# A change to a kernel

A Trainium2 kernel in raw Bass. Each change is traced through the code before it is run; then its result is given, and at the end why.

## The inputs

From the reference program:

~~~python
kernel_name = 'mk_seq_preln_d2_jaxref_r8_26b24a'
~~~

The reference program's inputs, by name, type and shape:

~~~text
L0_attn_x: float32 [2, 1024, 128]
L0_attn_ln_scale: float32 [128]
L0_attn_ln_bias: float32 [128]
L0_attn_Wq: float32 [128, 1024]
L0_attn_Wkv: float32 [128, 512]
L0_attn_qn_scale: float32 [64]
L0_attn_qn_bias: float32 [64]
L0_attn_kn_scale: float32 [64]
L0_attn_kn_bias: float32 [64]
L0_attn_Wout: float32 [1024, 128]
L0_ffn_W1: float32 [8, 128, 512]
L0_ffn_b1: float32 [8, 512]
L0_ffn_W2: float32 [8, 512, 128]
L0_ffn_b2: float32 [8, 128]
L0_ffn_Wr: float32 [128, 8]
L0_ffn_br: float32 [8]
L0_ffn_gamma: float32 [128]
L0_ffn_beta: float32 [128]
L1_attn_key_in: float32 [256, 4, 128]
L1_attn_value_in: float32 [256, 4, 128]
L1_attn_ln_g: float32 [128]
L1_attn_ln_b: float32 [128]
L1_attn_Wu: float32 [256, 128]
L1_attn_bu: float32 [256]
L1_attn_Wv: float32 [256, 128]
L1_attn_bv: float32 [256]
L1_attn_Wb: float32 [128, 128]
L1_attn_bb: float32 [128]
L1_attn_qqw: float32 [128]
L1_attn_qqb: float32 [128]
L1_attn_qkw: float32 [128]
L1_attn_qkb: float32 [128]
L1_attn_lqw: float32 [128]
L1_attn_lqb: float32 [128]
L1_attn_lkw: float32 [128]
L1_attn_lkb: float32 [128]
L1_attn_Wo: float32 [128, 256]
L1_attn_bo: float32 [128]
L1_attn_w_rel: float32 [127]
L1_ffn_w_gate: int32 [384, 128]
L1_ffn_w_up: int32 [384, 128]
L1_ffn_w_down: int32 [128, 384]
~~~

## The kernel

This version passes the check below. Parts that the changes do not touch are left out, as marked.

~~~python
from contextlib import ExitStack
import numpy as np
import concourse.bass as bass
from concourse import mybir
F32 = mybir.dt.float32
F32R = mybir.dt.float32r
I32 = mybir.dt.int32
U32 = mybir.dt.uint32
ALU = mybir.AluOpType
ACT = mybir.ActivationFunctionType
AX_X = mybir.AxisListType.X
P = 128
BATCH, SEQ, DIM = 2, 1024, 128
TILES = SEQ // P
HEADS, GROUPS, DH = 16, 4, 64
# ... lines 16 to 20 left out
EH, S = 256, 128
# ... lines 22 to 24 left out
HT = HID1 // P
# ... lines 26 to 29 left out
QB = 2 * P
# ... lines 31 to 38 left out
T = 4
CW = T * P
CHUNKS = BATCH * TILES // T
PAIRED = [0, 2, 1, 3]
LNS = 4 * CHUNKS
EARLY = TILES // T
# ... lines 45 to 55 left out
def build(nc, a, turn, out):
    with ExitStack() as ctx:
# ... lines 58 to 61 left out
        psum = ctx.enter_context(nc.psum_tensor("psum", [P, 4096], F32))
        x = sb("x", [P, BATCH, TILES, DIM])
# ... lines 64 to 66 left out
        gamma = sb("gamma", [P, DIM])
        beta = sb("beta", [P, DIM])
# ... lines 69 to 75 left out
        bo = sb("bo", [P, DIM])
# ... lines 77 to 79 left out
        ysum = sb("ysum", [P, CHUNKS])
# ... lines 81 to 84 left out
        b2s = sb("b2s", [1, BATCH, TOP, DIM])
# ... lines 86 to 89 left out
        first = first_layer(nc, a, xv, x, ident, wt, psum, sb, sem, shared)
        second = rest(nc, a, x, ident, wt, psum, sb, sem, out, shared, turn)
        block = ctx.enter_context(nc.Block())
        @block.sync
        def _(sp):
            first[0](sp)
            second[0](sp)
        @block.gpsimd
        def _(pool):
            first[1](pool)
            second[1](pool)
        @block.tensor
        def _(pe):
            second[2](pe, first[2](pe))
        @block.scalar
        def _(act):
            first[3](act)
            second[3](act)
        @block.vector
        def _(dve):
            first[4](dve)
            second[4](dve)
def up_weights(wproj):
    return wproj[:, 0:TOP * HID].rearrange("p (k f) -> p k f", f=HID)
def down_weights(wproj):
    return wproj[:, TOP * HID:2 * TOP * HID].rearrange("p (k t d) -> p k t d", t=FT, d=DIM)
def first_layer(nc, a, xv, x, ident, wt, psum, sb, sem, c):
    with ExitStack() as own:
# ... lines 118 to 124 left out
        wout = mine("wout", [P, HEADS // 2, DIM])
# ... lines 126 to 160 left out
        xn = [(spare(7), xnt[:, 1, :])[b].rearrange("p (j d) -> p j d", d=DIM) for b in range(BATCH)]
# ... lines 162 to 249 left out
        small += [(c["uvb_bias"][:, e:e + 1], column(v)) for e, v in enumerate(biases)]
        small += [(c["qk_cols"][:, n:n + 1], column(a[f"L1_attn_{v}"])) for n, v in enumerate(("qqw", "qkw", "qqb", "qkb"))]
# ... lines 252 to 274 left out
        def queries(t, m):
            at, g = place(m)
            return t[:, PAIRS * g:PAIRS * (g + 1), at * QB:(at + 1) * QB]
        def sync_part(sp):
            for h in range(2):
                sp.dma_start(x[:, 0, h * T:(h + 1) * T], xv[0][:, h * T:(h + 1) * T]).then_inc(x_in[0], 16)
            sp.dma_start(wproj[:, K_AT:K_AT + KV], a["L0_attn_Wkv"][:, 0:KV]).then_inc(wkv_in, 16)
            sp.dma_start(wproj[:, V_AT:V_AT + KV], a["L0_attn_Wkv"][:, KV:2 * KV]).then_inc(wkv_in, 16)
            sp.dma_start(wproj[:, Q_AT:Q_AT + INNER], a["L0_attn_Wq"]).then_inc(wq_in, 16)
            sp.dma_start(x[:, 1], xv[1]).then_inc(x_in[1], 16)
            sp.dma_start(raw[:, 0:2 * P].rearrange("p (t d) -> p t d", t=2), a["L1_attn_Wu"].rearrange("(t p) d -> p t d", p=P)).then_inc(r_in, 16)
            sp.dma_start(raw[:, 2 * P:4 * P].rearrange("p (t d) -> p t d", t=2), a["L1_attn_Wv"].rearrange("(t p) d -> p t d", p=P)).then_inc(r_in, 16)
            sp.dma_start(raw[:, 4 * P:5 * P], a["L1_attn_Wb"]).then_inc(r_in, 16)
            sp.dma_start(raw[:, W_O * P:W_GATE * P], a["L1_attn_Wo"]).then_inc(r_in, 16)
            sp.dma_start(rawi[:, 0:HID1].rearrange("p (t d) -> p t d", t=HT), a["L1_ffn_w_gate"].rearrange("(t p) d -> p t d", p=P)).then_inc(r_in, 16)
            sp.dma_start(rawi[:, HID1:2 * HID1].rearrange("p (t d) -> p t d", t=HT), a["L1_ffn_w_up"].rearrange("(t p) d -> p t d", p=P)).then_inc(r_in, 16)
            sp.dma_start(rawi[:, 2 * HID1:3 * HID1], a["L1_ffn_w_down"]).then_inc(r_in, 16)
            sp.dma_start(wout[:, :, :], a["L0_attn_Wout"].rearrange("(h p) d -> p h d", p=P)).then_inc(wout_in, 16)
            for dst, src in small:
                sp.dma_start(dst, src).then_inc(shared_in, 16)
            for b in range(BATCH):
                for m in range(SLOTS):
                    n = SLOTS * b + m
                    at, g = place(m)
                    sp.wait_ge(ql_made, TILES * b + 2 * at + 2)
                    for pair in range(4):
                        t, hp = divmod(pair, PAIRS)
                        sp.wait_ge(max_made, 4 * n + pair + 1)
                        for h in range(2):
                            sp.dma_start(ql[h * DH:h * DH + 1, PAIRS * g + hp, at * QB + t * P:at * QB + (t + 1) * P].bitcast(F32),
                                         nmx[n % 2][:, pair, h:h + 1], allow_slow_non_contiguous=True).then_inc(max_placed[n % 2], 16)
            sp.wait_ge(chosen0_made, 1)
            es = [sp.value_load(chosen[0:1, 0, k:k + 1], min_val=0, max_val=EXPERTS - 1) for k in range(TOP)]
            for k, e in enumerate(es):
                sp.dma_start(up_weights(wproj)[:, k, :], a["L0_ffn_W1"][bass.ds(e, 1), :, :].rearrange("e d f -> d (e f)")).then_inc(c["up_in"][0], 16)
            for k, e in enumerate(es):
                sp.dma_start(c["b1s"][:, 0, k, :], a["L0_ffn_b1"][bass.ds(e, 1), :].rearrange("e (t f) -> f (e t)", f=P), allow_slow_non_contiguous=True).then_inc(c["b1_in"][0], 16)
            for k, e in enumerate(es):
                sp.dma_start(down_weights(wproj)[:, k, :, :], a["L0_ffn_W2"][bass.ds(e, 1), :, :].rearrange("e (t f) d -> f (e t) d", f=P)).then_inc(c["down_in"][0], 16)
                sp.dma_start(c["b2s"][:, 0, k, :], a["L0_ffn_b2"][bass.ds(e, 1), :]).then_inc(c["down_in"][0], 16)
        def gpsimd_part(pool):
# ... lines 316 to 385 left out
            for b in range(BATCH):
# ... lines 387 to 392 left out
                for m in range(SLOTS):
                    n = SLOTS * b + m
                    to = acc[n % 2]
                    for u in range(1, ADDED + 1):
# ... lines 397 to 402 left out
                        pool.tensor_tensor(to, pt[0] if u == 1 else to, pt[u], ALU.add)\
                            .then_inc(pool_added, 1 if m < SLOTS - 1 or u < ADDED else 2)
                    if m < SLOTS - 1:
                        pool.wait_ge(pool_added, ADDS * n + ADDED)
                        pool.wait_ge(tail_made, 2 * (n + 1 - b))
                        pool.tensor_tensor(to, to, tail, ALU.add).then_inc(pool_added, 1)
# ... lines 409 to 414 left out
        def tensor_part(pe):
# ... lines 416 to 423 left out
            def project(b, j, to, first):
                return pe.matmul(to, xnt[:, b, j * P:(j + 1) * P], wproj[:, first:first + to.shape[1]], start=True, stop=True)
            def keys_values(b, s):
# ... lines 427 to 435 left out
                for first, to in zip((K_AT, V_AT), kv_at(b, s)):
                    for j in range(2):
                        last = project(b, 2 * s + j, to[:, j * KV:(j + 1) * KV], first)
                    last.then_inc(k_projected, 1)
            def turn_keys(b, s):
# ... lines 441 to 449 left out
                for g in range(GROUPS):
                    for j in range(2):
                        at = g * QB + j * P
                        last = pe.transpose(k_turn_at[:, at:at + P], kn[s % 2][:, j * GROUPS + g, :, :].rearrange("p t d -> p (t d)"), ident[:, :])
# ... lines 454 to 494 left out
            def unit_scores(n, k):
                b, m = divmod(n, SLOTS)
                at, g = place(m)
                pair, half = divmod(k, 2)
# ... lines 499 to 503 left out
                if k == 0 and g == 0:
                    pe.wait_ge(qh_made, TILES * b + 2 * at + 2)
                if n or k:
                    pe.wait_ge(part_made, 8 * n + k)
                for h in range(2):
                    last = pe.matmul(scores[:, h * 512:(h + 1) * 512],
                                     qh[rows(h), PAIRS * g + hp, at * QB + t * P:at * QB + (t + 1) * P],
                                     kh[rows(h), g, half * 512:(half + 1) * 512], start=True, stop=True)
                last.then_inc(scored, 1)
            def tile_scores(n, kt):
# ... lines 514 to 524 left out
                for k, (key, query) in enumerate(((kh, qh), (kh, ql), (kl, qh))):
# ... lines 526 to 542 left out
            def add_up(n):
# ... lines 544 to 548 left out
                for k, term in enumerate(terms):
# ... lines 550 to 555 left out
            def project_out(n):
# ... lines 557 to 559 left out
                for t in range(2):
                    for hp in range(PAIRS):
                        for s in range(2):
                            at = hp * QB + t * P + s * DH
                            last = pe.matmul(sums_of(n)[rows(s), t * P:(t + 1) * P], ot[:, at:at + DH], wout[:, PAIRS * g + hp, :],
# ... lines 565 to 674 left out
        def scalar_part(act):
            for k, name in enumerate(("qn_scale", "qn_bias", "kn_scale", "kn_bias")):
# ... lines 677 to 874 left out
        def vector_part(dve):
# ... lines 876 to 945 left out
            def low_keys(b, s):
                n = STEPS * b + s
                dve.wait_ge(kh_made, n + 1)
                at = slice(s * QB, (s + 1) * QB)
                dve.tensor_tensor(kl[:, :, at], k_turn_at.rearrange("p (g q) -> p g q", g=GROUPS), kh[:, :, at].bitcast(F32), ALU.subtract)\
# ... lines 951 to 957 left out
            def low_queries(b, j):
                n = TILES * b + j
                dve.wait_ge(qh_made, n + 1)
                at = slice(j * P, (j + 1) * P)
                dve.scalar_tensor_tensor(out=ql[:, :, at], in0=q_turn_at.rearrange("p (h q) -> p h q", q=P), scalar=q_bias[:, 0:1],
                                         in1=qh[:, :, at].bitcast(F32), op0=ALU.add, op1=ALU.subtract).then_inc(ql_made, 1)
            def largest(n, k):
                pair, half = divmod(k, 2)
                to = part[:, pair % 2, :, :]
                dve.wait_ge(scored, 8 * n + k + 1)
                dve.tensor_reduce(to[:, half, :], scores.rearrange("p (h k) -> p h k", h=2), AX_X, ALU.max, negate=True)\
                   .then_inc(part_made, 1)
                if half:
# ... lines 971 to 975 left out
                    dve.tensor_reduce(nmx[n % 2][:, pair, :], to.rearrange("p f h -> p h f"), AX_X, ALU.min).then_inc(max_made, 1)
# ... lines 977 to 1019 left out
            def add(n):
                b, m = divmod(n, SLOTS)
                at = x[:, b, 2 * place(m)[0]:2 * place(m)[0] + 2, :]
# ... lines 1023 to 1025 left out
                dve.tensor_tensor(at, at, sums_of(n)[:, 0:QB].rearrange("p (t d) -> p t d", d=DIM), ALU.subtract).then_inc(x_added, 1)
# ... lines 1027 to 1144 left out
def rest(nc, a, x, ident, wt, psum, sb, sem, out, c, turn):
    gamma, beta, bo, ones, br, wr = c["gamma"], c["beta"], c["bo"], c["ones_square"], c["br"], c["wr"]
    with ExitStack() as own:
# ... lines 1148 to 1150 left out
        xb = mine("xb", [P, CHUNKS, T, DIM])
# ... lines 1152 to 1154 left out
        minus = mine("minus", [P, CHUNKS, T])
        half_power = mine("half_power", [P, 2 * T])
        base_e = mine("base_e", [1, EXPERTS])
        y1 = mine("y1", [P, CHUNKS - EARLY, T, DIM])
        yb = mine("yb", [P, T, DIM])
        turned1 = mine("turned_rows", [P, CHUNKS - EARLY, CW])
# ... lines 1161 to 1164 left out
        w2s = [down_weights(c["wproj"]), mine("w2s", [P, TOP, FT, DIM])]
        b1s, b2s = c["b1s"], c["b2s"]
        b2w = mine("b2w", [1, BATCH, 2, DIM])
        uvb = mine("uvb", [P, CHUNKS, UVB // P, CW])
# ... lines 1169 to 1173 left out
        hid1 = [hid[i][:, HT:2 * HT, :] for i in range(2)]
# ... lines 1175 to 1177 left out
        inv_made = sem("inv_made")
# ... lines 1179 to 1200 left out
        uvb_made = sem("uvb_made")
        silu_made = sem("silu_made")
        heads_made = sem("heads_made")
        turned_q = sem("turned_q")
        prod_made = sem("prod_made")
        dots_made = sem("dots_made")
        kern_made = sem("kern_made")
        vu_made = [sem(f"vu_made{h}") for h in range(2)]
        gau_made = sem("gau_made")
        gau_taken = sem("gau_taken")
        pair_made = sem("pair_made")
        gate_made = sem("gate_made")
        up_taken = sem("up_taken")
        down_made = sem("down_made")
        x_final = sem("x_final")
        turn_in = sem("turn_in")
        stored = sem("stored")
        UP = TOP * FT
        IN = UVB // P
        ROWS_1 = CHUNKS - EARLY
        ROWS_2 = ROWS_1 + CHUNKS
        def batch_half(ch):
            return ch // 2, ch % 2
        def xc(ch):
            b, h = batch_half(ch)
            return x[:, b, T * h:T * (h + 1), :]
        def rows_of(ch):
            return c["xnt"][:, 1, ch * CW:(ch + 1) * CW].rearrange("p (t d) -> p t d", d=DIM) if ch < EARLY else y1[:, ch - EARLY, :, :]
        def turned(ch):
            return c["xnt"][:, 0, ch * CW:(ch + 1) * CW] if ch < EARLY else turned1[:, ch - EARLY, :]
        def wide(m):
            return psum[:, (m % 4) * CW:(m % 4 + 1) * CW]
        def by_token(m):
            return psum[:, (4 + m % 2) * CW:(5 + m % 2) * CW]
        def aside(b):
            return other(0) if b else by_token(0)
        def gau_at(h, n):
            m = 3 * h + n
            return wide(FIRST_OUT + m) if m < 4 else by_token(m)
        def other(m):
            return psum[:, (6 + m % 2) * CW:(7 + m % 2) * CW]
        FIRST_IN = CHUNKS * UP
        FIRST_OUT = FIRST_IN + CHUNKS * IN
        FIRST_PAIR = FIRST_OUT + 4
        def wait_wide(pe, m):
            m -= 4
            if m < 0:
                return
            if m < FIRST_IN:
                pe.wait_ge(gelu_made, m + 1)
            elif m < FIRST_OUT:
                pe.wait_ge(silu_made, m - FIRST_IN + 1)
            elif m < FIRST_PAIR:
                pe.wait_ge(gau_taken, m - FIRST_OUT + 1)
            else:
                pe.wait_ge(up_taken, (m - FIRST_PAIR) // 2 + 1)
        def wait_by_token(pe, m):
            if m >= 2:
                pe.wait_ge(token_out, m - 1)
        OTHER = ([("rows", n) for n in range(ROWS_2)]
                 + [("turned_q", 0), ("dots", 0), ("turned_q", 1), ("dots", 1)]
                 + [("rows", n) for n in range(ROWS_2, ROWS_2 + CHUNKS)])
        def wait_other(pe, m):
            if m < 2:
                return
            kind, n = OTHER[m - 2]
            if kind == "rows":
                pe.wait_ge(rows_kept, n + 1)
            elif kind == "turned_q":
                pe.wait_ge(prod_made, 3 * n + 3)
            else:
                pe.wait_ge(kern_made, n + 1)
        def sync_part(sp):
            sp.wait_ge(chosen_made, 1)
            es = [sp.value_load(chosen[0:1, 1, k:k + 1], min_val=0, max_val=EXPERTS - 1) for k in range(TOP)]
            for k, e in enumerate(es):
                sp.dma_start(w1s[1][:, k, :], a["L0_ffn_W1"][bass.ds(e, 1), :, :].rearrange("e d f -> d (e f)")).then_inc(up_in[1], 16)
            for k, e in enumerate(es):
                sp.dma_start(b1s[:, 1, k, :], a["L0_ffn_b1"][bass.ds(e, 1), :].rearrange("e (t f) -> f (e t)", f=P), allow_slow_non_contiguous=True).then_inc(b1_in[1], 16)
            for k, e in enumerate(es):
# ... lines 1281 to 1291 stand in the diff
            pool.wait_ge(pool_step, 2)
            roots = [0]
            wanted = [0]
            def root(k, which=0, first=True):
                wanted[0] += first
                roots[0] += 1
                pool.wait_ge(var_made, wanted[0])
                pool.tensor_tensor(inv[:, k, which, :], inv[:, k, which, :], half_power[:, 0:T], ALU.pow).then_inc(inv_made, 1)
            def shortcut(ch):
# ... lines 1301 to 1307 stand in the diff
                pool.tensor_scalar(minus[:, ch, :], minus[:, ch, :], -1.0, 0.0, ALU.mult, ALU.add).then_inc(pool_step, 1)
                pool.wait_ge(pool_step, 2 + 4 * ch + 3)
                for t in range(T):
                    last = pool.tensor_scalar(yb[:, t, :], xc(ch)[:, t, :], inv[:, k, 0, t:t + 1], minus[:, ch, t:t + 1], ALU.mult, ALU.add)
                last.then_inc(pool_step, 1)
                pool.wait_ge(pool_step, 2 + 4 * ch + 4)
                pool.tensor_tensor(xb[:, ch, :, :], xb[:, ch, :, :], yb[:, :, :], ALU.add).then_inc(short_made, 1)
            for ch in range(EARLY):
                pool.tensor_tensor(xb[:, ch, :, :], xc(ch), over_mid(beta[:, :], T), ALU.add).then_inc(beta_added, 1)
            for k in range(EARLY, CHUNKS):
                root(k)
            pool.wait_ge(shifted, 1)
            pool.tensor_tensor(router[:, 1, 2, :], base_e[:, :], router[:, 1, 1, :], ALU.pow).then_inc(exp_made, 1)
            pool.wait_ge(shifted, 2)
            pool.tensor_tensor(router[:, 1, 6, 0:1], base_e[:, 0:1], router[:, 1, 5, 0:1], ALU.pow).then_inc(exp_w, 1)
# ... lines 1323 to 1333 stand in the diff
            root(3 * CHUNKS + 3)
        def tensor_part(pe, project_out):
            others = [0]
            def next_other():
                wait_other(pe, others[0])
                others[0] += 1
                return other(others[0] - 1)
            def turn(n, ch):
                pe.wait_ge(rows_made, n + 1)
                at = next_other()
                for t in range(T):
                    last = pe.transpose(at[:, t * P:(t + 1) * P], rows_of(ch)[:, t, :], ident[:, :])
                last.then_inc(rows_turned, 1)
            def ffn_up(ch, first=0, end=UP):
                b = ch // 2
                if ch % 2 == 0 and first == 0:
                    pe.wait_ge(up_in[b], 16 * TOP)
                for n in range(first, end):
                    m = ch * UP + n
                    wait_wide(pe, m)
                    pe.matmul(wide(m), w1s[b][:, n // FT, (n % FT) * P:(n % FT + 1) * P], turned(ch),
                              start=True, stop=True).then_inc(hid_made, 1)
            def ffn_down(ch):
                b = ch // 2
                pe.wait_ge(gelu_made, (ch + 1) * UP)
                pe.wait_ge(w2_scaled, b + 1)
                wait_by_token(pe, ch)
                for t in range(T):
                    o = by_token(ch)[:, t * P:(t + 1) * P]
                    for n in range(UP):
                        last = pe.matmul(o, hid[ch % 2][:, n, t * P:(t + 1) * P], w2s[b][:, n // FT, n % FT, :],
                                         start=(n == 0), stop=(n == UP - 1))
                last.then_inc(ffn_made, 1)
            def gau_in(n, ch):
                pe.wait_ge(rows_kept, ROWS_1 + n + 1)
                for e in range(IN):
                    m = FIRST_IN + n * IN + e
                    wait_wide(pe, m)
                    pe.matmul(wide(m), wt[:, e * P:(e + 1) * P], turned(ch), start=True, stop=True).then_inc(uvb_made, 1)
            def turn_position(h):
                pe.wait_ge(heads_made, h + 1)
                pe.wait_ge(turn_in, 16)
                pe.matmul(next_other(), turn_q[:, :], heads[:, 1, 0, :], start=True, stop=True).then_inc(turned_q, 1)
            def gau_dots(h):
                at = next_other()
                for i, n in enumerate((0, 2, 1)):
                    pe.wait_ge(prod_made, 3 * h + i + 1)
                    for t in range(T):
                        last = pe.matmul(at[:, n * T + t:n * T + t + 1], prod[:, n, t * P:(t + 1) * P], ones[:, 0:1], start=True, stop=True)
                last.then_inc(dots_made, 1)
            def gau_out(h, n):
                m = 3 * h + n
                if m < 4:
                    wait_wide(pe, FIRST_OUT + m)
                else:
                    pe.wait_ge(token_out, m - 1)
                pe.wait_ge(vu_made[h], n + 1)
                for t in range(T):
                    for e in range(2):
                        last = pe.matmul(gau_at(h, n)[:, t * P:(t + 1) * P], vu[:, h, n, e, t * P:(t + 1) * P],
                                         wt[:, (W_O + e) * P:(W_O + e + 1) * P], start=(e == 0), stop=(e == 1))
                last.then_inc(gau_made, 1)
            def gate_up(n):
                pe.wait_ge(rows_kept, ROWS_2 + n + 1)
                for k in range(HT):
                    for s, w in enumerate((W_GATE, W_UP)):
                        m = FIRST_PAIR + 2 * (n * HT + k) + s
                        wait_wide(pe, m)
                        last = pe.matmul(wide(m), wt[:, (w + k) * P:(w + k + 1) * P], turned(PAIRED[n]), start=True, stop=True)
                    last.then_inc(pair_made, 1)
            def down(n):
                pe.wait_ge(up_taken, (n + 1) * HT)
                if n < 2:
                    pe.wait_ge(gau_taken, 5 + n)
# ... lines 1408 to 1415 stand in the diff
                pe.wait_ge(rows_kept, ROWS_1)
                for h in range(2):
                    last = pe.matmul(aside(1)[0:1, 0:EXPERTS], ysum[:, 2 + h:3 + h], wr[:, :], start=(h == 0), stop=(h == 1))
                last.then_inc(logits_made, 1)
            def spread(b):
                if b:
                    pe.wait_ge(wv_made, 1)
                pe.matmul(aside(b)[:, P:P + TOP], ones[0:1, :], wv[:, b, 0:TOP], start=True, stop=True).then_inc(wb_spread, 1)
            def spread_bias(b):
                pe.wait_ge(w2_scaled, b + 1)
                pe.matmul(aside(b)[:, 2 * P:3 * P], ones[0:1, :], b2w[:, b, 1, :], start=True, stop=True).then_inc(b2_spread, 1)
            ffn_up(0, 0, 3)
            project_out(BATCH * SLOTS - 1)
            ffn_up(0, 3, UP)
            spread(0)
            ffn_up(1, 0, 2)
            turn(0, 2)
            turn(1, 3)
            ffn_up(1, 2, 4)
            logits()
            spread_bias(0)
            ffn_up(1, 4, UP)
            pe.wait_ge(b2_added, 2)
            ffn_down(0)
            spread(1)
            ffn_down(1)
            spread_bias(1)
            ffn_up(2)
            ffn_up(3)
            ffn_down(2)
            pe.wait_ge(b2_added, CHUNKS)
            turn(ROWS_1, 0)
            turn(ROWS_1 + 1, 1)
            ffn_down(3)
            gau_in(0, 0)
            turn(ROWS_1 + 2, 2)
            gau_in(1, 1)
            gau_in(2, 2)
            turn(ROWS_1 + 3, 3)
            gau_in(3, 3)
            turn_position(0)
            gau_out(0, 0)
            gau_dots(0)
            gau_out(0, 1)
            gau_out(0, 2)
            turn_position(1)
            gau_out(1, 0)
            gau_dots(1)
            gau_out(1, 1)
            gau_out(1, 2)
            turn(ROWS_2, PAIRED[0])
            turn(ROWS_2 + 1, PAIRED[1])
            gate_up(0)
            gate_up(1)
            down(0)
            turn(ROWS_2 + 2, PAIRED[2])
            turn(ROWS_2 + 3, PAIRED[3])
            gate_up(2)
            down(1)
            gate_up(3)
            down(2)
            down(3)
        def scalar_part(act):
            def keep(n, ch, scale=None, bias=None, total=None):
                act.wait_ge(rows_turned, n + 1)
                at = other(OTHER.index(("rows", n)))
                if scale is None:
                    act.activation(turned(ch), at, ACT.Copy, **({} if total is None else dict(accum_out=total))).then_inc(rows_kept, 1)
                else:
                    act.activation(turned(ch), at, ACT.Identity, bias=bias, scale=scale).then_inc(rows_kept, 1)
            def gelu(ch, first=0, end=UP):
                b = ch // 2
                for n in range(first, end):
                    m = ch * UP + n
                    act.wait_ge(hid_made, m + 1)
                    if n == 0:
                        act.wait_ge(b1_in[b], 16 * TOP)
                        if ch >= 2:
                            act.wait_ge(ffn_made, ch - 1)
                    act.activation(hid[ch % 2][:, n, :], wide(m), ACT.Gelu, bias=b1s[:, b, n // FT, n % FT:n % FT + 1]).then_inc(gelu_made, 1)
# ... lines 1496 to 1510 left out
                    act.wait_ge(pair_made, n * HT + k + 1)
                    if n >= 2:
                        act.wait_ge(up_taken, (n - 2) * HT + k + 1)
                    act.activation(gate[n % 2][:, k, :], wide(FIRST_PAIR + 2 * (n * HT + k)), ACT.Silu).then_inc(gate_made, 1)
            gelu(0)
            gelu(1, 0, 2)
            keep(0, 2, total=ysum[:, 2:3])
            keep(1, 3, total=ysum[:, 3:4])
            gelu(1, 2, UP)
            for ch in range(2, CHUNKS):
                gelu(ch)
            keep(ROWS_1, 0, c["lng"][:, 0:1], c["lnb"][:, 0:1])
            keep(ROWS_1 + 1, 1, c["lng"][:, 0:1], c["lnb"][:, 0:1])
            silu(0, 0)
            keep(ROWS_1 + 2, 2, c["lng"][:, 0:1], c["lnb"][:, 0:1])
            silu(1, 1)
            silu(2, 2)
            keep(ROWS_1 + 3, 3, c["lng"][:, 0:1], c["lnb"][:, 0:1])
            gau_heads(0)
            silu(3, 3)
            gau_heads(1)
            keep(ROWS_2, PAIRED[0])
            keep(ROWS_2 + 1, PAIRED[1])
            gates(0)
            gates(1)
            keep(ROWS_2 + 2, PAIRED[2])
            keep(ROWS_2 + 3, PAIRED[3])
            gates(2)
            gates(3)
        def vector_part(dve):
            steps = [0]
            def link(ins):
                steps[0] += 1
                ins.then_inc(step, 1)
                dve.wait_ge(step, steps[0])
            def moments(k, rows, eps, outer=0.0):
                for t in range(T):
                    last = dve.bn_stats(stats[:, k, t, :], rows[:, t, :])
                link(last)
                for t in range(T):
                    last = dve.bn_aggr(mv[:, k, t, :], stats[:, k, t, :])
                link(last)
                last = dve.tensor_scalar(inv[:, k, 0, :], mv[:, k, :, 1], eps, None, ALU.add)
                if outer:
                    last = dve.tensor_scalar(inv[:, k, 1, :], mv[:, k, :, 1], 1.0 + outer, outer * eps, ALU.mult, ALU.add)
                last.then_inc(var_made, 1)
            def normalise(k, rows, ch, which=0):
                dve.wait_ge(inv_made, k + 1 - EARLY if k < CHUNKS else k + CHUNKS + 1 - EARLY)
                for t in range(T):
                    last = dve.tensor_scalar(rows_of(ch)[:, t, :], rows[:, t, :], mv[:, k, t, 0:1], inv[:, k, which, t:t + 1], ALU.subtract, ALU.mult)
                last.then_inc(rows_made, 1)
            def route():
                b = 1
                r = router[:, b, :, :]
                dve.wait_ge(logits_made, 1)
                link(dve.scalar_tensor_tensor(out=r[:, 0, :], in0=aside(b)[0:1, 0:EXPERTS], scalar=1.0 / SEQ, in1=br[:, :],
                                              op0=ALU.mult, op1=ALU.add))
                link(dve.tensor_reduce(wv[:, b, 3:4], r[:, 0, :], AX_X, ALU.max))
                dve.tensor_scalar(r[:, 1, :], r[:, 0, :], wv[:, b, 3:4], None, ALU.subtract).then_inc(shifted, 1)
                add_bias(0)
                dve.wait_ge(exp_made, 1)
                link(dve.tensor_reduce(wv[:, b, 2:3], r[:, 2, :], AX_X, ALU.add))
                link(dve.reciprocal(wv[:, b, 2:3], wv[:, b, 2:3]))
                link(dve.tensor_scalar(r[:, 3, :], r[:, 2, :], wv[:, b, 2:3], None, ALU.mult))
                link(dve.max(r[:, 4, :], r[:, 3, :]))
                dve.max_index(chosen[:, b, :], r[:, 4, :], r[:, 3, :]).then_inc(chosen_made, 1)
                dve.tensor_tensor(r[:, 5, 0:1], r[:, 4, 1:2], r[:, 4, 0:1], ALU.subtract).then_inc(shifted, 1)
                add_bias(1)
                dve.wait_ge(exp_w, 1)
                link(dve.tensor_scalar(r[:, 6, 1:2], r[:, 6, 0:1], 1.0, None, ALU.add))
                link(dve.reciprocal(wv[:, b, 0:1], r[:, 6, 1:2]))
                dve.tensor_tensor(wv[:, b, 1:2], wv[:, b, 0:1], r[:, 6, 0:1], ALU.mult).then_inc(wv_made, 1)
            def weigh(b):
                dve.wait_ge(wb_spread, b + 1)
                link(dve.tensor_copy(wb[:, b, :], aside(b)[:, P:P + TOP]))
                dve.wait_ge(down_in[b], 16 * 2 * TOP)
                if b:
                    dve.wait_ge(wv_made, 1)
                for k in range(TOP):
                    dve.tensor_scalar(w2s[b][:, k, :, :], w2s[b][:, k, :, :], wb[:, b, k:k + 1], None, ALU.mult)
# ... lines 1591 to 1597 stand in the diff
                dve.tensor_tensor(y, by_token(ch).rearrange("p (t d) -> p t d", d=DIM), y, ALU.add).then_inc(token_out, 1)
                dve.wait_ge(token_out, ch + 1)
                moments(k, y, LN_EPS)
                for t in range(T):
# ... lines 1602 to 1608 stand in the diff
                    last = dve.scalar_tensor_tensor(out=xc(ch)[:, t, :], in0=y[:, t, :], scalar=inv[:, k, 0, t:t + 1], in1=xb[:, ch, t, :],
                                                    op0=ALU.mult, op1=ALU.add)
                last.then_inc(new_x, 1)
# ... lines 1612 to 1618 stand in the diff
                last.then_inc(rows_made, 1)
            def gau_same(h):
                dve.wait_ge(heads_made, h + 1)
                if h:
                    dve.wait_ge(dots_made, 1)
                dve.tensor_tensor(prod[:, 0, :], heads[:, 0, 0, :], heads[:, 0, 1, :], ALU.mult).then_inc(prod_made, 1)
                dve.tensor_tensor(prod[:, 2, :], heads[:, 1, 0, :], heads[:, 1, 1, :], ALU.mult).then_inc(prod_made, 1)
            def gau_cross(h):
                dve.wait_ge(turned_q, h + 1)
                dve.tensor_tensor(prod[:, 1, :], other(OTHER.index(("turned_q", h))), heads[:, 0, 1, :], ALU.mult).then_inc(prod_made, 1)
            def products(h, n):
                l, m = ((0, 0), (1, 0), (1, 1))[n]
                dve.wait_ge(silu_made, (2 * l + h + 1) * IN)
                dve.tensor_tensor(vu[:, h, n, :, :], uvb[:, 2 * m + h, 2:4, :], uvb[:, 2 * l + h, 0:2, :], ALU.mult).then_inc(vu_made[h], 1)
            def gau_kernel(h):
                dve.wait_ge(dots_made, h + 1)
                dots = other(OTHER.index(("dots", h)))[:, 0:3 * T].rearrange("p (n t) -> p n t", t=T)
                link(dve.scalar_tensor_tensor(out=kern[:, h, 0, :, :], in0=dots, scalar=1.0 / CHUNK, in1=over_last(c["rel"][:, :], T),
                                              op0=ALU.mult, op1=ALU.add))
                dve.scalar_tensor_tensor(out=kern[:, h, 1, :, :], in0=kern[:, h, 0, :, :], scalar=0.0, in1=kern[:, h, 0, :, :],
                                         op0=ALU.max, op1=ALU.mult).then_inc(kern_made, 1)
            def take_gau(h, n, to, other_term):
                m = 3 * h + n
                dve.wait_ge(gau_made, m + 1)
                dve.wait_ge(kern_made, h + 1)
                for t in range(T):
                    last = dve.scalar_tensor_tensor(out=to[:, t, :], in0=gau_at(h, n)[:, t * P:(t + 1) * P], scalar=kern[:, h, 1, n, t:t + 1],
                                                    in1=other_term[:, t, :], op0=ALU.mult, op1=ALU.add)
                last.then_inc(gau_taken, 1)
            def add_gau(n):
                ch = PAIRED[n]
                l, h = batch_half(ch)
                dve.wait_ge(short_made, ch + 1)
                if l == 0:
                    take_gau(h, 0, xc(ch), xb[:, ch, :, :])
                    dve.wait_ge(gau_taken, 3 * h + 1)
                else:
                    take_gau(h, 1, xb[:, ch, :, :], xb[:, ch, :, :])
                    dve.wait_ge(gau_taken, 3 * h + 2)
                    take_gau(h, 2, xc(ch), xb[:, ch, :, :])
                    dve.wait_ge(gau_taken, 3 * h + 3)
                moments(3 * CHUNKS + n, xc(ch), LN_EPS)
            def last_rows(n):
                normalise(3 * CHUNKS + n, xc(PAIRED[n]), PAIRED[n])
            def gate_times_up(n, k):
                dve.wait_ge(gate_made, n * HT + k + 1)
                if k == 0 and n >= 2:
                    dve.wait_ge(down_made, n - 1)
                dve.tensor_tensor(hid1[n % 2][:, k, :], wide(FIRST_PAIR + 2 * (n * HT + k) + 1), gate[n % 2][:, k, :], ALU.mult)\
                   .then_inc(up_taken, 1)
            def after_gates(n):
                for k in range(HT):
                    gate_times_up(n, k)
            def final(n):
                dve.wait_ge(down_made, n + 1)
                dve.tensor_tensor(xc(PAIRED[n]), by_token(n).rearrange("p (t d) -> p t d", d=DIM), xc(PAIRED[n]), ALU.add)\
                   .then_inc(x_final, 1)
            def add_bias(ch):
                dve.wait_ge(b2_spread, ch // 2 + 1)
                if ch >= EARLY:
                    dve.wait_ge(rows_turned, ch - EARLY + 1)
                y = rows_of(ch)
                dve.tensor_tensor(y, y, over_mid(aside(ch // 2)[:, 2 * P:3 * P], T), ALU.add).then_inc(b2_added, 1)
            for ch in (2, 3):
                moments(ch, xc(ch), LN_EPS)
            for ch in (2, 3):
                normalise(ch, xc(ch), ch)
            weigh(0)
            route()
            weigh(1)
            after_ffn(0)
            for ch in (2, 3):
                add_bias(ch)
# ... lines 1692 to 1698 stand in the diff
            gau_cross(0)
            products(1, 1)
            products(1, 2)
            gau_kernel(0)
            add_gau(0)
            gau_same(1)
            gau_cross(1)
            add_gau(1)
            last_rows(0)
            gau_kernel(1)
            add_gau(2)
            last_rows(1)
            add_gau(3)
            gate_times_up(0, 0)
            last_rows(2)
            gate_times_up(0, 1)
            gate_times_up(0, 2)
            last_rows(3)
            after_gates(1)
            after_gates(2)
            final(0)
# ... lines 1720 to 1726 stand in the diff
    half = S // 2
    angle = np.float32(10000.0) ** (-np.arange(half, dtype=np.float32) / np.float32(half))
    cos, sin = np.cos(angle), np.sin(angle)
    turn = np.zeros((S, S), np.float32)
    at = np.arange(half)
    turn[at, at] = turn[at + half, at + half] = cos
    turn[at, at + half] = -sin
    turn[at + half, at] = sin
    return np.ascontiguousarray(turn.T)
def kernel(**inputs):
    import concourse.bacc as _bacc
    from concourse.bass_utils import run_bass_kernel_spmd as _run
    nc = _bacc.Bacc("TRN2", target_bir_lowering=False, num_devices=1)
    arrays, args = {}, {}
    for name, value in inputs.items():
        v = np.ascontiguousarray(value)
        arrays[f"in_{name}"] = v
        args[name] = nc.dram_tensor(f"in_{name}", v.shape, mybir.dt.from_np(v.dtype), kind="ExternalInput").ap()
    arrays["turn"] = turn_of_position_1()
    turn = nc.dram_tensor("turn", (S, S), F32, kind="ExternalInput").ap()
    shape, dtype = _OUTS[0]
    out = nc.dram_tensor("out_0", shape, mybir.dt.from_np(np.dtype(dtype)), kind="ExternalOutput").ap()
    build(nc, args, turn, out)
    r = _run(nc, [arrays], core_ids=[0])
    return r.results[0]["out_0"]
~~~

## The check

Each version is built for the chip and then run in the instruction-level simulator with its race detector on. The run must end, and the outputs must be finite and agree with the reference within bounds. A version can fail by a data race, a semaphore race, a deadlock, NaN or inf, wrong values, a read of memory that it has not written, or a refusal by the build. The simulator fills memory that was never written with NaN and refuses most reads of bytes that still belong to an earlier tile.

## Change 1, to the kernel above

~~~diff
--- before.py
+++ after.py
@@ -1281,11 +1281,15 @@
                 sp.dma_start(w2s[1][:, k, :, :], a["L0_ffn_W2"][bass.ds(e, 1), :, :].rearrange("e (t f) d -> f (e t) d", f=P)).then_inc(down_in[1], 16)
                 sp.dma_start(b2s[:, 1, k, :], a["L0_ffn_b2"][bass.ds(e, 1), :]).then_inc(down_in[1], 16)
             sp.dma_start(turn_q[:, :], turn).then_inc(turn_in, 16)
-            for n, ch in enumerate(PAIRED):
+            for n, ch in enumerate(PAIRED[:3]):
                 b, h = batch_half(ch)
                 sp.wait_ge(x_final, n + 1)
                 sp.dma_start(out[b].rearrange("(p j) d -> p j d", j=TILES)[:, T * h:T * (h + 1), :], xc(ch)).then_inc(stored, 16)
-            sp.wait_ge(stored, 16 * CHUNKS)
+            for half in range(2):
+                sp.wait_ge(x_final, CHUNKS + half)
+                sp.dma_start(out[1].rearrange("(p j) d -> p j d", j=TILES)[:, T + 2 * half:T + 2 * half + 2, :],
+                             xc(PAIRED[3])[:, 2 * half:2 * half + 2, :]).then_inc(stored, 16)
+            sp.wait_ge(stored, 16 * (CHUNKS + 1))
         def gpsimd_part(pool):
             pool.memset(base_e[:, :], float(np.e)).then_inc(pool_step, 1)
             pool.memset(half_power[:, :], -0.5).then_inc(pool_step, 1)
@@ -1301,7 +1305,7 @@
                 b, h = batch_half(ch)
                 k = 2 * CHUNKS + ch
                 pool.wait_ge(rows_made, ROWS_1 + ch + 1)
-                pool.wait_ge(inv_made, roots[0])
+                pool.wait_ge(inv_made, 3 * ch + ROWS_1 + 3)
                 pool.tensor_tensor(minus[:, ch, :], mv[:, k, :, 0], inv[:, k, 0, :], ALU.mult).then_inc(pool_step, 1)
                 pool.tensor_tensor(xb[:, ch, :, :], xc(ch), over_mid(bo[:, :], T), ALU.add).then_inc(pool_step, 1)
                 pool.wait_ge(pool_step, 2 + 4 * ch + 2)
@@ -1323,11 +1327,17 @@
             pool.wait_ge(rows_made, ROWS_1)
             for ch in range(EARLY, CHUNKS):
                 pool.tensor_tensor(xb[:, ch, :, :], xc(ch), over_mid(beta[:, :], T), ALU.add).then_inc(beta_added, 1)
-            for ch in range(CHUNKS):
+            def roots_of(ch):
                 root(CHUNKS + ch)
                 root(2 * CHUNKS + ch, 1)
                 root(2 * CHUNKS + ch, 0, False)
+            for ch in range(2):
+                roots_of(ch)
                 shortcut(ch)
+            roots_of(2)
+            roots_of(3)
+            shortcut(2)
+            shortcut(3)
             root(3 * CHUNKS)
             root(3 * CHUNKS + 1)
             root(3 * CHUNKS + 2)
@@ -1408,8 +1418,11 @@
                 else:
                     pe.wait_ge(x_final, n - 1)
                 for t in range(T):
+                    if n == CHUNKS - 1 and t == T // 2:
+                        last.then_inc(down_made, 1)
                     for k in range(HT):
-                        last = pe.matmul(by_token(n)[:, t * P:(t + 1) * P], hid1[n % 2][:, k, t * P:(t + 1) * P],
+                        to = other(0) if n == CHUNKS - 1 and t >= T // 2 else by_token(n)
+                        last = pe.matmul(to[:, t * P:(t + 1) * P], hid1[n % 2][:, k, t * P:(t + 1) * P],
                                          wt[:, (W_DOWN + k) * P:(W_DOWN + k + 1) * P], start=(k == 0), stop=(k == HT - 1))
                 last.then_inc(down_made, 1)
             def logits():
@@ -1591,7 +1604,7 @@
                 link(dve.tensor_scalar(b2w[:, b, 0, :], b2s[:, b, 0, :], wv[:, b, 0:1], None, ALU.mult))
                 dve.scalar_tensor_tensor(out=b2w[:, b, 1, :], in0=b2s[:, b, 1, :], scalar=wv[:, b, 1:2], in1=b2w[:, b, 0, :],
                                          op0=ALU.mult, op1=ALU.add).then_inc(w2_scaled, 1)
-            def after_ffn(ch, first=lambda: None, second=lambda: None):
+            def after_ffn(ch):
                 k = CHUNKS + ch
                 y = rows_of(ch)
                 dve.wait_ge(ffn_made, ch + 1)
@@ -1602,7 +1615,6 @@
                     last = dve.scalar_tensor_tensor(out=y[:, t, :], in0=y[:, t, :], scalar=mv[:, k, t, 0:1], in1=gamma[:, :],
                                                     op0=ALU.subtract, op1=ALU.mult)
                 link(last)
-                first()
                 dve.wait_ge(inv_made, 3 * ch + ROWS_1 + 1)
                 dve.wait_ge(beta_added, ch + 1)
                 for t in range(T):
@@ -1612,7 +1624,6 @@
                 dve.wait_ge(new_x, ch + 1)
                 k = 2 * CHUNKS + ch
                 moments(k, xc(ch), LN_EPS, LN_EPS)
-                second()
                 dve.wait_ge(inv_made, 3 * ch + ROWS_1 + 2)
                 for t in range(T):
                     last = dve.tensor_scalar(y[:, t, :], xc(ch)[:, t, :], mv[:, k, t, 0:1], inv[:, k, 1, t:t + 1], ALU.subtract, ALU.mult)
@@ -1692,7 +1703,9 @@
             dve.wait_ge(b2_added, CHUNKS)
             after_ffn(1)
             after_ffn(2)
-            after_ffn(CHUNKS - 1, lambda: products(0, 0), lambda: products(1, 0))
+            after_ffn(3)
+            products(0, 0)
+            products(1, 0)
             products(0, 1)
             products(0, 2)
             gau_same(0)
@@ -1720,7 +1733,11 @@
             after_gates(3)
             final(1)
             final(2)
-            final(3)
+            for half in range(2):
+                dve.wait_ge(down_made, CHUNKS + half)
+                at = xc(PAIRED[3])[:, 2 * half:2 * half + 2, :]
+                dve.tensor_tensor(at, (by_token(3), other(0))[half][:, 2 * half * P:2 * (half + 1) * P].rearrange("p (t d) -> p t d", d=DIM), at, ALU.add)\
+                   .then_inc(x_final, 1)
         return sync_part, gpsimd_part, tensor_part, scalar_part, vector_part
 _OUTS = [((BATCH, SEQ, DIM), "float32")]
 def turn_of_position_1():
~~~

### Trace

1. Diff walk, in order.
   - Sync: three whole-chunk stores, then two half-chunk stores of `xc(PAIRED[3])`. The final wait becomes `16 * (CHUNKS + 1)`. Touches `x_final`, `stored`, `out[1]`.
   - Pool `shortcut`: the wait on `inv_made` changes from `roots[0]` to `3 * ch + ROWS_1 + 3`.
   - Pool loop: `roots_of(2)` and `roots_of(3)` come before `shortcut(2)` and `shortcut(3)`. Touches `inv`, `minus`, `yb`, `xb`, `pool_step`.
   - PE `down(3)`: t = 2, 3 go to `other(0)`. There is an extra `down_made` increment after t = 1.
   - DVE `after_ffn`: the `first` and `second` hooks are removed. `products(0, 0)` and `products(1, 0)` follow `after_ffn(3)`.
   - DVE: `final(3)` becomes two half adds, one from `by_token(3)` and one from `other(0)`.

2. Constants: TILES = 8, T = 4, CHUNKS = 4, EARLY = 2, ROWS_1 = 2, ROWS_2 = 6, PAIRED = [0, 2, 1, 3], CW = 512. One CW of fp32 is 2 KiB, one bank. `wide` is banks 0-3, `by_token` is banks 4-5, `other` is banks 6-7.

3. Stores. `x_final` is incremented by `final(0)`, `final(1)`, `final(2)` and then by each half, giving 1, 2, 3, 4, 5. The loop over `PAIRED[:3]` waits for 1, 2, 3. The halves wait for `CHUNKS + half`, which is 4 and 5. `batch_half(3)` is (1, 1), so `out[1]` is right. The destination slices are 4:6 and 6:8, and `xc(3)` is `x[:, 1, 4:8, :]`, whose slices 0:2 and 2:4 match. Five DMAs give 80, and the last wait is 16 * 5 = 80. All increments must arrive, so the shared semaphore gives no partial reading.

4. Values of `inv_made`. The roots for k = 2, 3 bring it to 2. `roots_of(0)` gives 3, 4, 5; `roots_of(1)` gives 6, 7, 8; `roots_of(2)` gives 9, 10, 11; `roots_of(3)` gives 12, 13, 14. `shortcut(ch)` needs `inv[:, 8+ch, 0, :]`, the third root of its chunk. The new wait is 3*ch + 5: 5, 8, 11, 14. Each matches. DVE waits for 3*ch + 3 and 3*ch + 4 inside `after_ffn`, which are the first and second roots. `normalise(12)` waits for 12 + 4 + 1 - 2 = 15, the first root after 14. The order of roots is unchanged, so every number keeps its meaning. Only Pool increments this semaphore in the printed lines.

5. Does hoisting `roots_of(3)` above `shortcut(2)` close a cycle? `roots_of(3)` waits for `var_made` 9 and 10, from the two `moments` calls of `after_ffn(3)`. DVE gets there through `ffn_made` 4, `inv_made` 12 for the second call, `beta_added` 4 and `new_x`. `inv_made` 12 is Pool's first root of `roots_of(3)`, which needs only `var_made` 9. `beta_added` 4 was issued before the loop.
   - On PE, `ffn_down(3)` follows `turn(2, 0)` and `turn(3, 1)`, which need `rows_made` 3 and 4 from `after_ffn(0)` and `after_ffn(1)`. It then needs `token_out` 2 and `gelu_made` 4 * UP.
   - None of these waits on `short_made`. Its printed waiter is `add_gau`, which runs after `after_ffn(3)`. `add_gau(1)` uses chunk 2 and waits for 3, which `shortcut(2)` supplies.
   - Pool then needs `rows_made` 5 and 6, which the ends of `after_ffn(2)` and `after_ffn(3)` give. The final roots need `var_made` 11 to 14 from `add_gau(0)` to `add_gau(3)`, which wait for `short_made` 1, 3, 2 and 4, all supplied by the shortcuts before those roots. No cycle.

6. Data across the hoist. Could chunk 2's `xc`, `mv` or `inv` be overwritten before the delayed `shortcut(2)` reads them? `stats`, `mv` and `inv` are indexed by k (6 and 10 against 7 and 11). `xc(2)` is next written by `add_gau(1)`, behind `short_made` 3. `xb[:, 2]` is read by `after_ffn(2)` before `rows_made` 5, and `shortcut(2)` waits for that. These close.

7. `yb` is one buffer, and `shortcut(3)` now follows `shortcut(2)` directly. The write of `yb` in `shortcut(3)` waits for `pool_step` 2 + 12 + 3 = 17. That is the second `minus` operation of `shortcut(3)`, issued after the add of `shortcut(2)` that reads `yb`. The Trainium skill says GpSimd's queue is FIFO and that core k serves the same 16 partitions of every instruction. Reader and writer are both full-partition, so each core reads its own rows of `yb` before it writes them. `pool_step` rises by four per shortcut: 3-6, 7-10, 11-14, 15-18. The waits 2+4*ch+2, +3, +4 meet exactly those. `minus[:, ch, :]` is separate per chunk.

8. Hook removal. Before, chunk 3 ran the products after `link(last)` and after the second `moments`. Without them, is a DVE read after write left unguarded? `link(last)` itself waits for the gamma step. The scaled rows wait on Pool's root, which needed `var_made` from the last `moments` instruction. `mv` is linked inside `moments`. Closed by those waits.

9. Moved products. They wait for `silu_made` of IN and 2*IN. `silu(0, 0)` and `silu(1, 1)` depend on `gau_in`, and `uvb` has a slot per chunk. PE reaches `turn(ROWS_1 + 3, 3)` before any `gau_out`, so no wait on `vu_made` stands before `after_ffn(3)`. The increments of `vu_made[0]` stay in order n = 0, 1, 2, and so do those of `vu_made[1]`. The bodies of `silu` and `gau_heads` are partly omitted; the buffers and printed waits give them no new conflict.

10. `down(3)`, bank 5. It waits for `up_taken` 4*HT and `x_final` 2, so `final(1)` has released bank 5. At t = 2, before any new matmul is built, `last` is the t = 1, k = HT-1 matmul, and it receives the increment. `down_made` goes 3 to 4, then 5 after t = 3. `after_gates(3)` waits for only 2, and `final(2)` for 3. The skill says matmuls complete in program order, so 4 covers t = 0 and t = 1.

11. `down(3)`, bank 6. Could a former user still be reading it? Indices of `OTHER`: rows 0-5 are 0-5, turned_q/dots are 6-9, rows 6-9 are 10-13. Bank 6's last occupant is index 12, row 8, read by `keep(ROWS_2 + 2, ...)`. PE ran `gate_up(3)` earlier, with `rows_kept` at 6 + 3 + 1 = 10. That covers both row 8 and row 9, so bank 6 is idle. No later `next_other` call exists.
    - Accumulation: each t is its own group with start at k = 0, and t = 3 starts after t = 2 is finished. The skill's clearing of a whole bank's bits therefore hurts no open group.

12. Half adds. Half 0 waits for 4 and reads bank 5, columns 0:256, while PE writes bank 6. Half 1 waits for 5 and reads bank 6, columns 256:512, where t = 2, 3 wrote `t * P`. Both views are [P, 2, 128], with one PSUM input, one SBUF input and an fp32 SBUF output, legal for VectorE. The DVE read of bank 4 in `final(2)` overlaps neither. The store of half 0 reads `x[:, 1, 4:6]` while DVE writes 6:8, disjoint bytes. The local names `at`, `half` and `to` shadow nothing that the printed closures read.

13. Weighing. No fault was found. The riskiest new access is PE's write of bank 6 in `down(3)`, closed by `pe.wait_ge(rows_kept, ROWS_2 + n + 1)` in `gate_up(3)`. Next is the Pool hoist, closed because `after_ffn(3)` has no wait on `short_made`. The forecast is a pass.

Verdict before the run: it passes the check (chance of passing: 94 in 100).

### Result

The version passed the check. It also gave the right result on a Trainium2 chip.

## Why change 1 passed

A near version failed with a data race:

~~~text
PsumBankConflict: PSUM bank conflict (core 0): DVE READ(psum) and the earlier PE WRITE(psum) both use PSUM bank 5, partitions 0-31, and nothing orders them: the earlier instruction is PE instruction #3590 and engine DVE is only synchronized with PE instructions through #3584.
Prior Instruction I-6423 :  PE Matmult out=[dt.float32@psum_set+2944:[[4096, 128], [1, 128]]] in=[dt.float32@wt_set+1920:[[2048, 128], [1, 128]], dt.float32@hid1_set+2944:[[4096, 128], [1, 128]]] start_tensor_calc=False stop_tensor_calc=True tile_size=(128, 128) tile_position=(0, 0)  update:S[down_made]++1
[cut]
~~~

From that version to this one:

~~~diff
--- before.py
+++ after.py
@@ -1422,5 +1422,6 @@
                         last.then_inc(down_made, 1)
                     for k in range(HT):
-                        last = pe.matmul(by_token(n)[:, t * P:(t + 1) * P], hid1[n % 2][:, k, t * P:(t + 1) * P],
+                        to = other(0) if n == CHUNKS - 1 and t >= T // 2 else by_token(n)
+                        last = pe.matmul(to[:, t * P:(t + 1) * P], hid1[n % 2][:, k, t * P:(t + 1) * P],
                                          wt[:, (W_DOWN + k) * P:(W_DOWN + k + 1) * P], start=(k == 0), stop=(k == HT - 1))
                 last.then_inc(down_made, 1)
@@ -1736,5 +1737,5 @@
                 dve.wait_ge(down_made, CHUNKS + half)
                 at = xc(PAIRED[3])[:, 2 * half:2 * half + 2, :]
-                dve.tensor_tensor(at, by_token(3)[:, 2 * half * P:2 * (half + 1) * P].rearrange("p (t d) -> p t d", d=DIM), at, ALU.add)\
+                dve.tensor_tensor(at, (by_token(3), other(0))[half][:, 2 * half * P:2 * (half + 1) * P].rearrange("p (t d) -> p t d", d=DIM), at, ALU.add)\
                    .then_inc(x_final, 1)
         return sync_part, gpsimd_part, tensor_part, scalar_part, vector_part
~~~

The place most easily broken is the last chunk's split evacuation. DVE now starts adding half 0 as soon as `down_made` reaches 4, while PE still has t = 2 and t = 3 of `down(3)` to write. The line that keeps this safe is `to = other(0) if n == CHUNKS - 1 and t >= T // 2 else by_token(n)`. The late matmuls go to bank 6, and half 0 is read from bank 5.

The near version kept every t in `by_token(3)`. Its message names a PE write at `psum_set+2944`. That is 5 * 512 + 384, so bank 5, t = 3, the stop matmul that updates `down_made`. DVE is synchronised only through #3584, six instructions before #3590. With HT = 3 (inferred from the `gate_times_up` calls), those six are the matmuls of t = 2 and t = 3, so the DVE read is likely half 0's. Its columns 0:256 are disjoint from the write, but the rule is per bank and quadrant, as both the message and the Trainium skill's PSUM page have it.

Bank 6 is free because `pe.wait_ge(rows_kept, ROWS_2 + n + 1)` in `gate_up(3)` requires 10, after ScalarE's last read of it. Half 1 waits for `down_made` 5.

The trace in hindsight. The forecast was right. Steps 10 to 12 decided it: the increment after t = 1, the idle bank 6, and half 0 reading bank 5 "while PE writes bank 6". Recounted: `inv_made` 5, 8, 11, 14; `pool_step` 17; `rows_kept` 10; `stored` 80. Step 9 leans on left-out `silu` and `gau_heads` bodies. The pass settles that doubt for the simulator, and the chip gave the right result in its run. Step 13 ranked the bank 6 write as riskiest, and that is the same redirection the near version lacked.

To carry over. When a PSUM evacuation is split so that one engine reads the first part before TensorE has finished the rest, check that the two parts lie in different banks (or at least different quadrants), since disjoint columns of one bank and quadrant still conflict. Then check that the borrowed bank's last reader is waited for.
